# A change to a kernel

A Trainium2 kernel in raw Bass. Each change is traced through the code before it is run; then its result is given, and at the end why.

## The inputs

From the reference program:

~~~python
kernel_name = 'mk_vit_tower_d1_tok_img256_r4_9300f0'
~~~

The reference program's inputs, by name, type and shape:

~~~text
x: float32 [4, 1, 1024, 64]
L0_tok_d_gamma_batched: float32 [1024, 1024]
L0_tok_Wq: float32 [64, 64]
L0_tok_bq: float32 [64]
L0_tok_Wk: float32 [64, 64]
L0_tok_bk: float32 [64]
L0_tok_Wv: float32 [64, 64]
L0_tok_bv: float32 [64]
L0_tok_Wo: float32 [64, 64]
L0_tok_bo: float32 [64]
L0_tok_prelu_a: float32 []
L0_attn_Wx: float32 [64, 128]
L0_attn_bx: float32 [128]
L0_attn_Wbc: float32 [64, 256]
L0_attn_bbc: float32 [256]
L0_attn_Wd: float32 [64, 128]
L0_attn_bd: float32 [128]
L0_attn_Wy: float32 [128, 64]
L0_attn_by: float32 [64]
L0_ffn_gate_w: float32 [64, 16]
L0_ffn_gate_b: float32 [16]
L0_ffn_w1: float32 [16, 64, 128]
L0_ffn_w2: float32 [16, 64, 128]
L0_ffn_w3: float32 [16, 128, 64]
~~~

## The kernel

This version passes the check below. Parts that the changes do not touch are left out, as marked.

~~~python
from contextlib import ExitStack
import concourse.bass as bass
from concourse import mybir
F32 = mybir.dt.float32
F32R = mybir.dt.float32r
BF16 = mybir.dt.bfloat16
I32 = mybir.dt.int32
ALU = mybir.AluOpType
ACT = mybir.ActivationFunctionType
AX_X = mybir.AxisListType.X
PE_ENGINE = mybir.EngineType.PE
P = 128
NB, T, D = 4, 1024, 64
CH = 128
NE, HID = 16, 128
HALVES, UNITS = 2, 4
BH = NB // HALVES
CW = T // 2
JT = T // P
UT = BH * CW // P
HT = 2 * UT
STEPS = JT
BLOCKS = BH * T * 2 // P + NE
GB = 4
GROUPS = BLOCKS // GB
EPS = 1e-5
# ... lines 27 to 36 stand in the diff
        def sem(name):
            return ctx.enter_context(nc.semaphore(name))
        slots_dram = [nc.dram_tensor(f"slots{h}", [BLOCKS * P, 2 * D], F32).ap() for h in range(HALVES)]
        results_dram = [nc.dram_tensor(f"results{h}", [BLOCKS * P, D], F32).ap() for h in range(HALVES)]
        x_raw = sb("x_raw", [P, NB * T])
# ... lines 42 to 45 left out
        mixed = sb("mixed", [P, 2, BH, CW])
        ret = sb("ret", [P, CW])
        h = sb("h", [P, HALVES, HT, D])
        centered = sb("centered", [P, 2, UT, D])
        squares = sb("squares", [P, 2, UT, D])
# ... lines 51 to 53 left out
        ssm_rows = sb("ssm_rows", [P, UT, 2 * D])
        ffn_rows = sb("ffn_rows", [P, HALVES, HT, 2 * D])
        ssm_in = sb("ssm_in", [P, BH, CW], F32R)
        gate_in = sb("gate_in", [P, BH, CW], F32R)
        keep = sb("keep", [P, 2, CW])
        take = sb("take", [P, 2, CW])
        xb = sb("xb", [P, 2, CW])
        cb = sb("cb", [P, 2, CW])
        drive = take
        state = sb("state", [P, BH, 2, CW])
        read = cb
# ... lines 65 to 75 stand in the diff
        ones = sb("ones", [P, P], BF16)
        rank_of = sb("rank_of", [P, NE])
        not_first = sb("not_first", [P, NE, HT])
        ones16 = sb("ones16", [P, NE])
        block_no = sb("block_no", [1, BLOCKS])
        iota_i = sb("iota_i", [P, BLOCKS], I32)
        zeros = sb("zeros", [P, 256])
# ... lines 83 to 92 stand in the diff
        n_blocks = sb("n_blocks", [P, NE])
        blocks_to = sb("blocks_to", [P, NE])
        first_slot = sb("first_slot", [P, NE])
# ... lines 96 to 102 stand in the diff
        expd = sb("expd", [P, HALVES, HT])
        den = sb("den", [P, HALVES, HT])
        weight = sb("weight", [P, HALVES, HT, 2])
# ... lines 106 to 113 left out
        res = over_dg(4 * wide, narrow, D)
        w3_sb = place[:, 4 * wide + narrow:4 * wide + narrow + NE * D]
# ... lines 116 to 128 stand in the diff
        consts_pool = sem("consts_pool")
        consts = sem("consts")
        w_split_hi, w_split = sem("w_split_hi"), sem("w_split")
# ... lines 132 to 137 stand in the diff
        var_done = [sem("var1"), sem("var2")]
        std_done = [sem("std1"), sem("std2")]
        norm_done = [sem("norm1"), sem("norm2")]
        high_done = [sem("high1"), sem("high2")]
        rows_done = [sem("rows1"), sem("rows2")]
        turned = [sem("turned1"), sem("turned2")]
        in_done = [sem("in1"), sem("in2")]
        db_done, xc_done, sig_done, b_read = sem("db_done"), sem("xc_done"), sem("sig_done"), sem("b_read")
        xb_done, cb_done = sem("xb_done"), sem("cb_done")
        u_done, scan_done, read_done = sem("u_done"), sem("scan_done"), sem("read_done")
        wy_done, h2_done = sem("wy_done"), sem("h2_done")
        gate_done, logits_done = sem("gate_done"), sem("logits_done")
        chosen_done, count_done, count_read = sem("chosen_done"), sem("count_done"), sem("count_read")
        slot_done, owner_done, diff_done, exp_done = sem("slot_done"), sem("owner_done"), sem("diff_done"), sem("exp_done")
        w12_hi_done, w12_lo_done = sem("w12_hi_done"), sem("w12_lo_done")
# ... lines 153 to 155 left out
        hid_done, silu_done, act_done = sem("hid_done"), sem("silu_done"), sem("act_done")
        aturned, ain_done = sem("aturned"), sem("ain_done")
        res_done, res_read = sem("res_done"), sem("res_read")
        stored = [sem("stored0"), sem("stored1")]
        gathered = [sem(f"gathered{i}") for i in range(HALVES * COMBINES)]
        combined = sem("combined")
        out_done = sem("out_done")
        dve_step = sem("dve_step")
# ... lines 164 to 183 stand in the diff
                    sp.dma_start(dg[:, th, 2 * jj:2 * jj + 2, :],
# ... lines 185 to 191 stand in the diff
            sp.wait_ge(consts, 1)
            for hh in range(HALVES):
                flat = slots_dram[hh].rearrange("(p a z c) e -> p a z (c e)", p=P, a=ZEROINGS, c=2)
# ... lines 195 to 202 stand in the diff
                n = hh * GROUPS + g
                if g == 0:
                    sp.wait_ge(scattered[hh], 16 * 2 * HT)
                if n >= 2:
                    sp.wait_ge(sturned, n - 1)
# ... lines 208 to 233 left out
        def _(pool):
            n = [0]
            def link(ins):
                n[0] += 1
                ins.then_inc(consts_pool, 1)
                pool.wait_ge(consts_pool, n[0])
# ... lines 240 to 252 left out
            link(pool.iota(iota_i[:, :], [[1, BLOCKS]], 0, 0))
            pool.tensor_copy(block_no[:, :], iota_i[0:1, :]).then_inc(consts, 1)
            pool.wait_ge(scores_done, UNITS * STEPS)
# ... lines 256 to 262 stand in the diff
                pool.wait_ge(slot_done, hh + 1)
                for i in range(HT):
# ... lines 265 to 268 left out
            def gather(hh):
                n0 = hh * GROUPS
                for s in range(2):
# ... lines 272 to 277 stand in the diff
                            pool.indirect_dma_start(
                                out=back_v[:, hh, i, k, :], out_offset=None, in_=results_dram[hh],
                                in_offset=bass.IndirectOffsetOnAxis(ap=slot_i[:, hh, i, k:k + 1], axis=0)
# ... lines 281 to 286 left out
        def _(s):
            def projections(hh):
                for use in range(2, 10):
                    b, kind, th = (use - 2) // 4, (use - 2) % 4 // 2, use % 2
                    s.wait_ge(proj_done, 10 * hh + use + 1)
                    dst = qk[:, hh, 1 if kind == 0 else 0, b * T + th * CW:b * T + (th + 1) * CW]
                    s.activation(dst, ring[:, use % 4, :], ACT.Identity,
                                 bias=vec[:, (BK if kind == 0 else BQ):(BK if kind == 0 else BQ) + 1]).then_inc(proj_high, 1)
            def norm_squares(which, u):
                s.wait_ge(center[which], u + 1)
                if u >= 1:
                    s.wait_ge(var_done[which], u)
                s.activation(squares[:, which], centered[:, which], ACT.Square).then_inc(squared[which], 1)
            def norm_std(which, u):
                s.wait_ge(var_done[which], u + 1)
                s.activation(stats[:, which, 3, :], stats[:, which, 2, :], ACT.Sqrt, scale=1.0 / D,
                             bias=eps[:, 0:1]).then_inc(std_done[which], 1)
            def rows_of(which, u):
                hh, c = unit_of(u)
                return ssm_rows[:, :, :] if which == 0 else ffn_rows[:, hh, c * UT:(c + 1) * UT, :]
            def norm_high(which, u):
# ... lines 308 to 313 stand in the diff
                for b in range(BH):
                    s.wait_ge(turned[which], 2 * u + b + 1)
                    if u >= 1:
                        if which == 0:
                            s.wait_ge(xc_done, 2 * u)
                        else:
                            s.wait_ge(gate_done, u)
                    s.activation(dst[:, b, :], (bank6, bank7)[b][:, :], ACT.Copy).then_inc(in_done[which], 1)
            def sigmoids(u, b):
                w = 2 * u + b
                s.wait_ge(db_done, w + 1)
                if w >= 2:
# ... lines 326 to 331 stand in the diff
                if w >= 2:
                    s.wait_ge(u_done, w - 1)
                    s.wait_ge(wy_done, u)
# ... lines 335 to 341 stand in the diff
                    if b == BH:
                        s.wait_ge(proj_done, 10)
                    c = b % BH * T
                    s.activation(x_parts[:, c:c + T], x_raw[:, b * T:(b + 1) * T], ACT.Copy).then_inc(x_high, 1)
            x_highs(0)
# ... lines 347 to 393 stand in the diff
                    s.wait_ge(hid_done, n - 1)
                s.activation(slots_t[:, n % 2].rearrange("p n c -> p (n c)"), ring[:, 0, :], ACT.Copy).then_inc(sin_done, 1)
# ... lines 396 to 415 left out
        def _(pe):
            def split_product(dst, moving, lo_col, n, last=True):
# ... lines 418 to 424 stand in the diff
                    if use >= 4:
                        pe.wait_ge(proj_free, 10 * hh + use - 3)
                    if use < 2:
                        b = use
                        pe.wait_ge(x_split, hh * BH + b + 1)
                        for j in range(JT):
                            x0 = b * T + j * P
                            for part, w in enumerate((w_hi, w_lo)):
                                mm = pe.matmul(ring[:, use, j * D:(j + 1) * D], x_parts[:, x0:x0 + P],
# ... lines 434 to 439 left out
            def scores(u, j):
                m = u * STEPS + j
                hh, th = unit_of(u)
                if j == 0:
                    pe.wait_ge(proj_free, 10 * hh + 10)
                if m >= 2:
                    pe.wait_ge(mixed_done, m - 1)
                for b in range(BH):
                    for part in range(2):
                        mm = pe.matmul(ring[:, 2 * (m % 2) + b, :], qk[:, hh, 1 + part, b * T + j * P:b * T + (j + 1) * P],
                                       qk[:, hh, 0, b * T + th * CW:b * T + (th + 1) * CW],
                                       start=part == 0, stop=part == 1)
                mm.then_inc(scores_done, 1)
            def pv(u, j):
                m = u * STEPS + j
                hh, th = unit_of(u)
                pe.wait_ge(mixed_done, m + 1)
                if j == 0 and u >= 1:
                    pe.wait_ge(ret_done, u)
                for b in range(BH):
# ... lines 460 to 487 stand in the diff
                    mm.then_inc(turned[which], 1)
            def delta_and_b(u, b):
                w = 2 * u + b
                pe.wait_ge(in_done[0], 2 * u + 2)
# ... lines 492 to 513 stand in the diff
                    mm = pe.matmul(bank5[:, i * D:(i + 1) * D], read[:, b, t * P:(t + 1) * P], wy_sb[:, :],
# ... lines 515 to 566 stand in the diff
                pe.wait_ge(ld_slots[n % 2], 16 * (n // 2 + 1))
                if n >= 1:
                    pe.wait_ge(sin_done, n)
                for k in range(GB):
                    mm = pe.transpose(ring[:, 0, k * P:(k + 1) * P], slots[:, n % 2, k, :], ident[:, :])
                mm.then_inc(sturned, 1)
# ... lines 573 to 619 left out
        def _(dve):
            steps = [0]
            def link(ins):
                steps[0] += 1
                ins.then_inc(dve_step, 1)
                dve.wait_ge(dve_step, steps[0])
            def row_of(c0, n, shape):
                return row[:, c0:c0 + n].unsqueeze(1).broadcast_to(shape)
            def x_lows(hh):
                for b in range(hh * BH, (hh + 1) * BH):
                    dve.wait_ge(x_high, b + 1)
                    c = slice(b % BH * T, (b % BH + 1) * T)
                    dve.tensor_tensor(x_parts[D:P, c], x_raw[D:P, b * T:(b + 1) * T], x_parts[D:P, c],
                                      ALU.subtract).then_inc(x_split, 1)
# ... lines 634 to 648 left out
            def mix_step(u, j):
                m = u * STEPS + j
                hh, th = unit_of(u)
                if u < 2 and j % 2 == 0:
                    dve.wait_ge(load_of_dg(th, j), 16)
                dve.wait_ge(scores_done, m + 1)
                if m >= 2:
                    dve.wait_ge(pv_done, m - 1)
                dve.tensor_tensor(mixed[:, m % 2], ring[:, 2 * (m % 2):2 * (m % 2) + 2, :],
                                  dg[:, th, j, :].unsqueeze(1).broadcast_to([P, BH, CW]), ALU.mult).then_inc(mixed_done, 1)
            def unit_h(u):
                hh, c = unit_of(u)
                return h[:, hh, c * UT:(c + 1) * UT, :]
# ... lines 662 to 672 stand in the diff
                hu = unit_h(u)
                link(dve.tensor_reduce(stats[:, which, 0, :], hu, AX_X, ALU.add))
                link(dve.tensor_scalar(stats[:, which, 1, :], stats[:, which, 0, :], -1.0 / D, None, ALU.mult))
                dve.tensor_tensor(centered[:, which], hu, stats[:, which, 1, :].unsqueeze(2).broadcast_to([P, UT, D]),
                                  ALU.add).then_inc(center[which], 1)
# ... lines 678 to 680 left out
            def norm_scale(which, u):
# ... lines 682 to 685 left out
                dve.tensor_tensor(normed[:, which], centered[:, which],
                                  stats[:, which, 4, :].unsqueeze(2).broadcast_to([P, UT, D]), ALU.mult).then_inc(norm_done[which], 1)
            def norm_low(which, u):
                hh, c = unit_of(u)
# ... lines 690 to 703 stand in the diff
                dve.wait_ge(u_done, w + 1)
                start = 0.0 if c == 0 else state[:, b, 0, CW - 1:CW]
                dve.tensor_tensor_scan(state[:, b, c, :], keep[:, w % 2, :], drive[:, w % 2, :], start,
                                       ALU.mult, ALU.add).then_inc(scan_done, 1)
                dve.wait_ge(scan_done, w + 1)
                dve.wait_ge(cb_done, w + 1)
                dve.tensor_tensor(read[:, b, :], state[:, b, c, :], cb[:, w % 2, :], ALU.mult).then_inc(read_done, 1)
            def residual(u):
                hu = unit_h(u)
                dve.wait_ge(wy_done, u + 1)
                dve.tensor_tensor(hu, bank5[:, :].rearrange("p (i d) -> p i d", d=D), hu, ALU.add).then_inc(h2_done, 1)
                dve.wait_ge(h2_done, u + 1)
                link(dve.tensor_tensor(hu, hu, row_of(RY, D, [P, UT, D]), ALU.add))
# ... lines 717 to 726 stand in the diff
                for k in range(2):
                    link(dve.tensor_reduce(best[:, hh, k, :], lg, AX_X, ALU.max))
# ... lines 729 to 732 left out
                    if k == 0:
                        link(dve.scalar_tensor_tensor(out=lg, in0=top[:, 0], scalar=-3e38, in1=lg,
# ... lines 735 to 740 stand in the diff
                link(dve.tensor_tensor_scan(counts_to[:, :, :].rearrange("p e i -> p (e i)"),
# ... lines 742 to 758 left out
            def owners(hh):
                link(dve.tensor_tensor(owner[:, :, :], blocks_to[0:1, :].unsqueeze(1).broadcast_to([1, BLOCKS, NE]),
                                       block_no[:, :].unsqueeze(2).broadcast_to([1, BLOCKS, NE]), ALU.is_le))
                link(dve.tensor_reduce(owner_f[:, :], owner[:, :, :], AX_X, ALU.add))
                link(dve.tensor_scalar(owner_f[:, :], owner_f[:, :], float(NE - 1), None, ALU.min))
                dve.tensor_copy(owner_i[:, hh, :], owner_f[:, :]).then_inc(owner_done, 1)
            def weights(hh):
                dve.wait_ge(exp_done, hh + 1)
                link(dve.tensor_scalar(den[:, hh, :], expd[:, hh, :], 1.0, None, ALU.add))
# ... lines 768 to 818 stand in the diff
                dve.wait_ge(silu_done, n + 1)
# ... lines 820 to 822 left out
                dve.tensor_tensor(act[:, n % 2], h2, silu[:, n % 2], ALU.mult).then_inc(act_done, 1)
# ... lines 824 to 842 left out
def kernel(**inputs):
# ... lines 844 to 846 left out
    def a(name):
        return np.asarray(inputs[name])
    def both(m):
        return np.concatenate([m, m], axis=0)
# ... lines 851 to 867 stand in the diff
    nc = bacc.Bacc("TRN2", target_bir_lowering=False, num_devices=1)
# ... lines 869 to 873 left out
~~~

## The check

Each version is built for the chip and then run in the instruction-level simulator with its race detector on. The run must end, and the outputs must be finite and agree with the reference within bounds. A version can fail by a data race, a semaphore race, a deadlock, NaN or inf, wrong values, a read of memory that it has not written, or a refusal by the build. The simulator fills memory that was never written with NaN and refuses most reads of bytes that still belong to an earlier tile.

## Change 1, to the kernel above

~~~diff
--- before.py
+++ after.py
@@ -27,10 +27,24 @@
 ZEROINGS = 4
 LAST_TILES = 4
 COMBINES = HT // LAST_TILES
-Q0, K0, V0, X0, B0, C0, D0, G0, WCOLS = 0, 128, 256, 320, 448, 576, 704, 832, 848
+Q0, K0, X0, B0, C0, D0, G0, V0, WCOLS = 0, 128, 256, 384, 512, 640, 768, 784, 848
 BQ, BK, BX, BB, BC, BD, PRELU, NVEC = 0, 1, 2, 3, 4, 5, 6, 7
-RV, RO, RY, RG, NROW = 0, 64, 128, 192, 208
-def build_layer(nc, xT, dgT, wproj, vecs, rows, wo, wy, w12, w3, out):
+RO, RY, RG, RV, NROW = 0, 64, 128, 144, 208
+VW, VB, VO, VCOLS = 0, 128, 256, 320
+K_NORM1 = 2
+K_TURN1 = 6
+K_SSM = 7
+K_OUT = 12
+K_NORM2 = 13
+K_TURN2 = 19
+K_GATE = 20
+K_CHOOSE = 21
+K_COUNT = 22
+K_PLACE = 23
+K_OWNER = 24
+SLOTS = UNITS * STEPS + K_OWNER + 1
+W12_SLOTS = [33, 34, 36, 38]
+def build_layer(nc, xT, dgT, wproj, vecs, rows, wvo, wy, w12, w3, out):
     with ExitStack() as ctx:
         def sb(name, shape, dt=F32):
             return ctx.enter_context(nc.sbuf_tensor(name, shape, dt))
@@ -65,11 +79,11 @@
         w_raw = mixed[:, :, :, :].rearrange("p a b n -> p (a b n)")[:, 0:WCOLS]
         w_hi = sb("w_hi", [P, WCOLS], F32R)
         w_lo = sb("w_lo", [P, WCOLS], F32R)
+        gate_w = sb("gate_w", [P, 2 * NE], F32R)
         vec = sb("vec", [P, NVEC])
         neg_bd = sb("neg_bd", [P, 1])
         eps = sb("eps", [P, 1])
         row = sb("row", [P, NROW])
-        wo_sb = sb("wo_sb", [P, D])
         wy_sb = sb("wy_sb", [P, D])
         ident = sb("ident", [P, P])
         before = sb("before", [P, P], BF16)
@@ -83,10 +97,9 @@
         logits = sb("logits", [P, HT, NE])
         best = sb("best", [P, HALVES, 2, HT])
         top = sb("top", [P, 2, HT, NE])
-        spare = [buf[:, 1].rearrange("p i d -> p (i d)") for buf in (centered, squares)]
-        r_a, slot = (spare[1][:, k * HT * NE:(k + 1) * HT * NE].rearrange("p (i e) -> p i e", e=NE) for k in range(2))
-        counts, counts_to = (spare[0][:, k * HT * NE:(k + 1) * HT * NE].rearrange("p (e i) -> p e i", i=HT)
-                             for k in range(2))
+        r_a, slot = (x_raw[:, k * HT * NE:(k + 1) * HT * NE].rearrange("p (i e) -> p i e", e=NE) for k in range(2))
+        counts, counts_to = (x_raw[:, k * HT * NE:(k + 1) * HT * NE].rearrange("p (e i) -> p e i", i=HT)
+                             for k in range(2, 4))
         r_b = sb("r_b", [P, HT])
         chosen = sb("chosen", [P, HT, NE], BF16)
         n_int = sb("n_int", [P, NE], I32)
@@ -96,7 +109,7 @@
         offset = counts_to
         slot_f = sb("slot_f", [P, HT, 2])
         slot_i = sb("slot_i", [P, HALVES, HT, 2], I32)
-        owner = centered[0:1].rearrange("p a i d -> p (a i d)")[:, 0:BLOCKS * NE].rearrange("p (n e) -> p n e", e=NE)
+        owner = x_raw[0:1, 4 * HT * NE:4 * HT * NE + BLOCKS * NE].rearrange("p (n e) -> p n e", e=NE)
         owner_f = sb("owner_f", [1, BLOCKS])
         owner_i = sb("owner_i", [1, HALVES, BLOCKS], I32)
         diff = sb("diff", [P, HALVES, HT])
@@ -116,13 +129,17 @@
         slots_t = qk[:, 0, 2, 0:wide].rearrange("p (s n c) -> p s n c", s=2, c=P)
         w12_hi = qk[:, 0, 0:2, :].rearrange("p a n -> p (a n)")
         w12_lo = qk[:, 1, 0:2, :].rearrange("p a n -> p (a n)")
+        w12_stage = x_raw[:, BH * T:NB * T].rearrange("p (s n) -> p s n", s=2)
         back_v = x_raw[:, :].rearrange("p (h i k d) -> p h i k d", h=HALVES, k=2, d=D)
+        wvo_sb = mixed[0:D, 1, 1, 0:VCOLS]
+        bb = ssm_rows[:, :, :].rearrange("p i c -> p (i c)").rearrange("p (s n) -> p s n", s=2)
         ring = ctx.enter_context(nc.psum_tensor("ring", [P, 4, CW], F32))
         acc = ctx.enter_context(nc.psum_tensor("acc", [P, CW], F32))
         bank5 = ctx.enter_context(nc.psum_tensor("bank5", [P, CW], F32))
         bank6 = ctx.enter_context(nc.psum_tensor("bank6", [P, CW], F32))
         bank7 = ctx.enter_context(nc.psum_tensor("bank7", [P, CW], F32))
-        ld_w, ld_vec, ld_wo, ld_wy, ld_w3, ld_w12 = (sem(f"ld_{n}") for n in ("w", "vec", "wo", "wy", "w3", "w12"))
+        ld_w, ld_vec, ld_wo, ld_wy, ld_w3 = (sem(f"ld_{n}") for n in ("w", "vec", "wo", "wy", "w3"))
+        ld_w12 = [sem(f"ld_w12_{i}") for i in range(4)]
         ld_x = [sem(f"ld_x{i}") for i in range(NB)]
         ld_dg = [sem(f"ld_dg{i}") for i in range(8)]
         zeroed = sem("zeroed")
@@ -132,6 +149,8 @@
         x_high, x_split = sem("x_high"), sem("x_split")
         proj_done, proj_high, proj_free = sem("proj_done"), sem("proj_high"), sem("proj_free")
         scores_done, mixed_done, pv_done, ret_done = sem("scores_done"), sem("mixed_done"), sem("pv_done"), sem("ret_done")
+        gate_w_done = sem("gate_w_done")
+        vo_done, bb_done, b_done = sem("vo_done"), sem("bb_done"), sem("b_done")
         y_done, y_read = sem("y_done"), sem("y_read")
         center = [sem("center1"), sem("center2")]
         squared = [sem("squared1"), sem("squared2")]
@@ -164,20 +183,18 @@
         block = ctx.enter_context(nc.Block())
         def unit_of(u):
             return u // 2, u % 2
-        def cycle(g):
-            return (g if g < UNITS else None, g - 1 if 0 <= g - 1 < UNITS else None,
-                    g - 2 if 0 <= g - 2 < UNITS else None)
         def load_of_dg(th, j):
             return ld_dg[4 * th + j // 2]
         @block.sync
         def _(sp):
-            sp.dma_start(w_raw[:, :], wproj).then_inc(ld_w, 16)
-            sp.dma_start(vec[:, :], vecs).then_inc(ld_vec, 16)
-            sp.dma_start(row[:, :], rows).then_inc(ld_vec, 16)
+            sp.dma_start(w_raw[:, 0:V0], wproj).then_inc(ld_w, 16)
+            sp.dma_start(wvo_sb, wvo).then_inc(ld_wo, 16)
             def load_x(b):
                 for r in (0, D):
                     sp.dma_start(x_raw[r:r + D, b * T:(b + 1) * T], xT[b]).then_inc(ld_x[b], 16)
             load_x(0)
+            sp.dma_start(vec[:, :], vecs).then_inc(ld_vec, 16)
+            sp.dma_start(row[:, 0:RV], rows).then_inc(ld_vec, 16)
             load_x(1)
             for th in range(2):
                 for jj in range(4):
@@ -185,7 +202,6 @@
                                  dgT[2 * jj * P:(2 * jj + 2) * P, th * CW:(th + 1) * CW]
                                  .rearrange("(a p) t -> p a t", p=P)).then_inc(ld_dg[4 * th + jj], 16)
                 if th == 0:
-                    sp.dma_start(wo_sb[:, :], wo).then_inc(ld_wo, 16)
                     sp.dma_start(wy_sb[:, :], wy).then_inc(ld_wy, 16)
                     load_x(2)
                     load_x(3)
@@ -195,8 +211,11 @@
                 for i in range(ZEROINGS):
                     sp.dma_start(flat[:, i], zeros[:, :].unsqueeze(1).broadcast_to([P, flat.shape[2], 256])).then_inc(zeroed, 16)
             sp.wait_ge(x_split, NB)
-            for r in (0, D):
-                sp.dma_start(x_raw[r:r + D, :], w12).then_inc(ld_w12, 16)
+            for i in range(4):
+                if i >= 2:
+                    sp.wait_ge(w12_lo_done, i - 1)
+                for r in (0, D):
+                    sp.dma_start(w12_stage[r:r + D, i % 2, :], w12[:, i * 1024:(i + 1) * 1024]).then_inc(ld_w12[i], 16)
             sp.wait_ge(mixed_done, UNITS * STEPS)
             sp.dma_start(w3_sb[:, :], w3).then_inc(ld_w3, 16)
             def load_slots(hh, g):
@@ -256,7 +275,7 @@
             for i in range(4):
                 c = slice(i * 1024, (i + 1) * 1024)
                 pool.wait_ge(w12_hi_done, i + 1)
-                pool.tensor_tensor(w12_lo[:, c], x_raw[:, c], w12_hi[:, c], ALU.subtract).then_inc(w12_lo_done, 1)
+                pool.tensor_tensor(w12_lo[:, c], w12_stage[:, i % 2, :], w12_hi[:, c], ALU.subtract).then_inc(w12_lo_done, 1)
             def scatter(hh):
                 pool.wait_ge(zeroed, 16 * HALVES * ZEROINGS)
                 pool.wait_ge(rows_done[1], 2 * hh + 2)
@@ -272,6 +291,7 @@
                     pool.wait_ge(stored[s], 16 * ((n0 + GROUPS) // 2))
                 if hh == 0:
                     pool.wait_ge(w12_lo_done, 4)
+                    pool.wait_ge(owner_done, HALVES)
                 for m in range(COMBINES):
                     for i in range(m * LAST_TILES, (m + 1) * LAST_TILES):
                         for k in range(2):
@@ -308,6 +328,7 @@
                 s.wait_ge(norm_done[which], u + 1)
                 if which == 0 and u >= 1:
                     s.wait_ge(turned[0], 2 * u)
+                    s.wait_ge(b_read, 2 * u)
                 s.activation(rows_of(which, u)[:, :, 0:D].bitcast(F32R), normed[:, which], ACT.Copy).then_inc(high_done[which], 1)
             def take_turned(which, u):
                 dst = ssm_in if which == 0 else gate_in
@@ -326,6 +347,9 @@
                     s.wait_ge(scan_done, w - 1)
                 s.activation(take[:, w % 2, :], bank6[:, :], ACT.Sigmoid, bias=vec[:, BD:BD + 1]).then_inc(sig_done, 1)
                 s.activation(keep[:, w % 2, :], bank6[:, :], ACT.Sigmoid, scale=-1.0, bias=neg_bd[:, 0:1]).then_inc(sig_done, 1)
+                s.wait_ge(b_done, w + 1)
+                s.wait_ge(turned[0], 2 * u + 2)
+                s.activation(bb[:, b, :], bank7[:, :], ACT.Identity, bias=vec[:, BB:BB + 1]).then_inc(bb_done, 1)
             def x_and_c(u, b):
                 w = 2 * u + b
                 s.wait_ge(xc_done, w + 1)
@@ -335,7 +359,12 @@
                 s.activation(xb[:, w % 2, :], bank7[:, :], ACT.Identity, bias=vec[:, BX:BX + 1]).then_inc(xb_done, 1)
                 s.activation(cb[:, w % 2, :], bank6[:, :], ACT.Identity, bias=vec[:, BC:BC + 1]).then_inc(cb_done, 1)
             s.wait_ge(ld_w, 16)
-            s.activation(w_hi[:, :], w_raw[:, :], ACT.Copy).then_inc(w_split_hi, 1)
+            s.activation(w_hi[:, 0:V0], w_raw[:, 0:V0], ACT.Copy).then_inc(w_split_hi, 1)
+            s.wait_ge(w_split, 1)
+            s.activation(gate_w[:, 0:NE], w_hi[:, G0:G0 + NE].bitcast(F32), ACT.Copy)
+            s.activation(gate_w[:, NE:2 * NE], w_lo[:, G0:G0 + NE].bitcast(F32), ACT.Copy).then_inc(gate_w_done, 1)
+            s.wait_ge(vo_done, 1)
+            s.activation(w_hi[:, V0:V0 + D], acc[:, 0:D], ACT.Copy).then_inc(w_split_hi, 1)
             def x_highs(hh):
                 for b in range(hh * BH, (hh + 1) * BH):
                     s.wait_ge(ld_x[b], 32)
@@ -347,47 +376,51 @@
             s.wait_ge(ld_vec, 32)
             projections(0)
             s.wait_ge(consts, 1)
-            for g in range(UNITS + 2):
-                mix, first, second = cycle(g)
-                if g == 1:
+            def take_y(u):
+                s.wait_ge(pv_done, (u + 1) * STEPS)
+                if u >= 1:
+                    s.wait_ge(y_done, u)
+                s.activation(ret[:, :], acc[:, :], ACT.Copy).then_inc(ret_done, 1)
+            def w12_high(i):
+                s.wait_ge(ld_w12[i], 32)
+                s.wait_ge(scores_done, 2 * STEPS)
+                c = slice(i * 1024, (i + 1) * 1024)
+                s.activation(w12_hi[:, c], w12_stage[:, i % 2, :], ACT.Copy).then_inc(w12_hi_done, 1)
+            for m in range(SLOTS):
+                if m == 2 * STEPS:
+                    projections(1)
+                for u in range(UNITS):
+                    k = m - (u + 1) * STEPS
+                    if k == K_NORM2 + 1:
+                        norm_squares(1, u)
+                    if k == K_NORM2 + 2:
+                        norm_std(1, u)
+                    if k == K_NORM2 + 3:
+                        norm_high(1, u)
+                    if k == K_TURN2:
+                        take_turned(1, u)
+                    if k == 0:
+                        take_y(u)
+                    if k == K_NORM1:
+                        norm_squares(0, u)
+                    if k == K_NORM1 + 1:
+                        norm_std(0, u)
+                    if k == K_NORM1 + 2:
+                        norm_high(0, u)
+                    if k == K_TURN1:
+                        take_turned(0, u)
+                    if k in (K_SSM, K_SSM + 2):
+                        sigmoids(u, (k - K_SSM) // 2)
+                    if k in (K_SSM + 1, K_SSM + 3):
+                        x_and_c(u, (k - K_SSM) // 2)
+                    if k == K_COUNT and u % 2 == 1:
+                        hh = u // 2
+                        s.wait_ge(diff_done, hh + 1)
+                        s.activation(expd[:, hh, :], diff[:, hh, :], ACT.Exp).then_inc(exp_done, 1)
+                if m == STEPS:
                     x_highs(1)
-                if g == 2:
-                    projections(1)
-                if second is not None:
-                    norm_squares(1, second)
-                if first is not None:
-                    norm_squares(0, first)
-                if second is not None:
-                    norm_std(1, second)
-                if first is not None:
-                    norm_std(0, first)
-                if second is not None:
-                    norm_high(1, second)
-                if first is not None:
-                    norm_high(0, first)
-                if second is not None:
-                    take_turned(1, second)
-                if first is not None:
-                    take_turned(0, first)
-                    sigmoids(first, 0)
-                    x_and_c(first, 0)
-                    sigmoids(first, 1)
-                    x_and_c(first, 1)
-                if g == 2:
-                    s.wait_ge(ld_w12, 32)
-                    s.wait_ge(scores_done, 2 * STEPS)
-                    for i in range(4):
-                        c = slice(i * 1024, (i + 1) * 1024)
-                        s.activation(w12_hi[:, c], x_raw[:, c], ACT.Copy).then_inc(w12_hi_done, 1)
-                if second is not None and second % 2 == 1:
-                    hh = second // 2
-                    s.wait_ge(diff_done, hh + 1)
-                    s.activation(expd[:, hh, :], diff[:, hh, :], ACT.Exp).then_inc(exp_done, 1)
-                if mix is not None:
-                    s.wait_ge(pv_done, (mix + 1) * STEPS)
-                    if mix >= 1:
-                        s.wait_ge(y_done, mix)
-                    s.activation(ret[:, :], acc[:, :], ACT.Copy).then_inc(ret_done, 1)
+                if m in W12_SLOTS:
+                    w12_high(W12_SLOTS.index(m))
             def take_slots(n):
                 s.wait_ge(sturned, n + 1)
                 if n >= 2:
@@ -418,7 +451,7 @@
                 pe.matmul(dst, w_hi[:, lo_col:lo_col + n], moving, start=True, stop=False)
                 return pe.matmul(dst, w_lo[:, lo_col:lo_col + n], moving, start=False, stop=True)
             def projections(hh):
-                pe.wait_ge(w_split, 1)
+                pe.wait_ge(w_split, 2)
                 if hh:
                     pe.wait_ge(mixed_done, 2 * STEPS)
                 for use in range(10):
@@ -460,28 +493,25 @@
                     mm = pe.matmul(acc[b * D:(b + 1) * D, :], v[:, hh, b, j, :], mixed[:, m % 2, b, :],
                                    start=j == 0, stop=j == JT - 1)
                 mm.then_inc(pv_done, 1)
-            def y_product(u):
+            def turn_y(u):
                 pe.wait_ge(ret_done, u + 1)
-                if u == 0:
-                    pe.wait_ge(ld_wo, 16)
-                else:
-                    pe.wait_ge(h2_done, u)
-                    pe.wait_ge(xb_done, 2 * u)
-                for i in range(UT):
-                    b, t = i % BH, i // BH
-                    mm = pe.matmul((bank5, bank7)[b][:, t * D:(t + 1) * D], ret[b * D:(b + 1) * D, t * P:(t + 1) * P],
-                                   wo_sb[b * D:(b + 1) * D, :], start=True, stop=True)
+                pe.wait_ge(y_read, u)
+                if u >= 2:
+                    pe.wait_ge(h2_done, u - 1)
+                for t in range(UT // BH):
+                    mm = pe.transpose(bank5[:, t * P:(t + 1) * P], ret[:, t * P:(t + 1) * P], ident[:, :])
                 mm.then_inc(y_done, 1)
             def turn_rows(which, u):
                 hh, c = unit_of(u)
                 rows_ = ssm_rows[:, :, :] if which == 0 else ffn_rows[:, hh, c * UT:(c + 1) * UT, :]
                 pe.wait_ge(rows_done[which], u + 1)
-                if which == 0 and u >= 1:
-                    pe.wait_ge(in_done[1], 2 * u)
-                pe.wait_ge(y_read, 2 * min(u + 1 + which, UNITS))
-                if which == 1:
-                    pe.wait_ge(xb_done, 2 * u + 2)
-                    pe.wait_ge(cb_done, 2 * u + 2)
+                latest = u if which == 0 else min(u + 2, UNITS)
+                pe.wait_ge(xb_done, 2 * latest)
+                pe.wait_ge(cb_done, 2 * latest)
+                before_ = u - 1 if which == 0 else u
+                if before_ >= 1:
+                    pe.wait_ge(in_done[1], 2 * before_)
+                    pe.wait_ge(logits_done, before_)
                 for b in range(BH):
                     for t in range(UT // BH):
                         mm = pe.transpose((bank6, bank7)[b][:, t * P:(t + 1) * P], rows_[:, t * BH + b, :], ident[:, :])
@@ -492,22 +522,22 @@
                 if b == 1:
                     pe.wait_ge(cb_done, w)
                     pe.wait_ge(xb_done, w)
-                split_product(bank6[:, :], ssm_in[:, b, :], D0, CH)
-                split_product(bank7[:, :], ssm_in[:, b, :], B0, CH).then_inc(db_done, 1)
+                split_product(bank6[:, :], ssm_in[:, b, :], D0, CH).then_inc(db_done, 1)
+                split_product(bank7[:, :], ssm_in[:, b, :], B0, CH).then_inc(b_done, 1)
             def x_and_c(u, b):
                 w = 2 * u + b
-                pe.wait_ge(b_read, w + 1)
-                split_product(bank7[:, :], ssm_in[:, b, :], X0, CH)
                 pe.wait_ge(sig_done, 2 * w + 2)
-                split_product(bank6[:, :], ssm_in[:, b, :], C0, CH).then_inc(xc_done, 1)
+                split_product(bank6[:, :], ssm_in[:, b, :], C0, CH)
+                pe.wait_ge(bb_done, w + 1)
+                split_product(bank7[:, :], ssm_in[:, b, :], X0, CH).then_inc(xc_done, 1)
             def ssm_out(u):
                 if u == 0:
                     pe.wait_ge(ld_wy, 16)
-                    pe.wait_ge(y_read, 2)
-                else:
-                    pe.wait_ge(logits_done, u)
-                    if u % 2 == 0:
-                        pe.wait_ge(count_read, u // 2)
+                pe.wait_ge(y_read, min(u + 2, UNITS))
+                if u >= 1:
+                    pe.wait_ge(h2_done, u)
+                if u == UNITS - 1:
+                    pe.wait_ge(count_read, 1)
                 pe.wait_ge(read_done, 2 * u + 2)
                 for i in range(UT):
                     b, t = i % BH, i // BH
@@ -515,52 +545,51 @@
                                    start=True, stop=True)
                 mm.then_inc(wy_done, 1)
             def gate(u):
+                pe.wait_ge(gate_w_done, 1)
                 pe.wait_ge(in_done[1], 2 * u + 2)
-                pe.wait_ge(y_read, 2 * min(u + 2, UNITS))
-                pe.wait_ge(h2_done, u + 1)
                 for i in range(UT):
                     b, t = i % BH, i // BH
-                    for part, w in enumerate((w_hi, w_lo)):
-                        mm = pe.matmul(bank5[:, i * NE:(i + 1) * NE], gate_in[:, b, t * P:(t + 1) * P],
-                                       w[:, G0:G0 + NE], start=part == 0, stop=part == 1)
+                    mm = pe.matmul(bank6[:, i * 2 * NE:(i + 1) * 2 * NE], gate_in[:, b, t * P:(t + 1) * P],
+                                   gate_w[:, :], start=True, stop=True)
                 mm.then_inc(gate_done, 1)
             def count(hh):
                 pe.wait_ge(chosen_done, hh + 1)
+                pe.wait_ge(h2_done, 3 + hh)
                 picked = chosen[:, :, :].rearrange("p i e -> p (i e)")
                 pe.matmul(bank5[:, 0:HT * NE], before[:, :], picked, start=True, stop=True)
                 pe.matmul(bank5[:, HT * NE:2 * HT * NE], ones[:, :], picked, start=True, stop=True).then_inc(count_done, 1)
+            pe.wait_ge(ld_wo, 16)
+            pe.matmul(acc[:, 0:D], wvo_sb[:, VW:VW + P], wvo_sb[:, VO:VO + D], start=True, stop=True)
+            pe.matmul(acc[:, D:2 * D], wvo_sb[:, VB:VB + P], wvo_sb[:, VO:VO + D], start=True, stop=True).then_inc(vo_done, 1)
             projections(0)
             pe.wait_ge(consts, 1)
-            for g in range(UNITS + 2):
-                mix, first, second = cycle(g)
-                if g == 2:
+            for m in range(SLOTS):
+                if m == 2 * STEPS:
                     projections(1)
-                for j in range(STEPS):
-                    if mix is not None:
-                        scores(mix, j)
-                        if j >= 1:
-                            pv(mix, j - 1)
-                    if j == 0 and second is not None:
-                        ssm_out(second)
-                    if j == 0 and first is not None:
-                        y_product(first)
-                    if j == 4 and second is not None:
-                        turn_rows(1, second)
-                    if j == 4 and first is not None:
-                        turn_rows(0, first)
-                    if j == 5 and second is not None:
-                        gate(second)
-                    if j == 5 and first is not None:
-                        delta_and_b(first, 0)
-                    if j == 6 and second is not None and second % 2 == 1:
-                        count(second // 2)
-                    if j == 6 and first is not None:
-                        x_and_c(first, 0)
-                        delta_and_b(first, 1)
-                    if j == 7 and first is not None:
-                        x_and_c(first, 1)
-                if mix is not None:
-                    pv(mix, JT - 1)
+                if m < UNITS * STEPS:
+                    scores(m // STEPS, m % STEPS)
+                    if m % STEPS >= 1:
+                        pv(m // STEPS, m % STEPS - 1)
+                for u in range(UNITS):
+                    k = m - (u + 1) * STEPS
+                    if k == K_GATE:
+                        gate(u)
+                    if k == K_TURN2:
+                        turn_rows(1, u)
+                    if k == K_OUT:
+                        ssm_out(u)
+                    if k in (K_SSM, K_SSM + 2):
+                        delta_and_b(u, (k - K_SSM) // 2)
+                    if k in (K_SSM + 1, K_SSM + 3):
+                        x_and_c(u, (k - K_SSM) // 2)
+                    if k == K_TURN1:
+                        turn_rows(0, u)
+                    if k == 0:
+                        turn_y(u)
+                    if k == K_COUNT and u % 2 == 1:
+                        count(u // 2)
+                if m < UNITS * STEPS and m % STEPS == STEPS - 1:
+                    pv(m // STEPS, STEPS - 1)
             experts = {}
             def turn_slots(hh, g):
                 n = hh * GROUPS + g
@@ -662,11 +691,9 @@
             def prelu(u):
                 dve.wait_ge(y_done, u + 1)
                 hu = unit_h(u)
-                for b in range(BH):
-                    dve.tensor_tensor(hu.rearrange("p (t b) d -> p t b d", b=BH)[:, :, b, :],
-                                      (bank5, bank7)[b][:, 0:UT // BH * D].rearrange("p (t d) -> p t d", d=D),
-                                      row_of(RO, D, [P, UT // BH, D]), ALU.add).then_inc(y_read, 1)
-                dve.wait_ge(y_read, 2 * u + 2)
+                dve.tensor_tensor(hu, bank5[:, :].rearrange("p (i d) -> p i d", d=D), row_of(RO, D, [P, UT, D]),
+                                  ALU.add).then_inc(y_read, 1)
+                dve.wait_ge(y_read, u + 1)
                 link(dve.tensor_scalar(prelu_neg, hu, 0.0, vec[:, PRELU:PRELU + 1], ALU.min, ALU.mult))
                 link(dve.scalar_tensor_tensor(out=hu, in0=hu, scalar=0.0, in1=prelu_neg, op0=ALU.max, op1=ALU.add))
             def norm_center(which, u):
@@ -690,14 +717,12 @@
                 rows_ = ssm_rows[:, :, :] if which == 0 else ffn_rows[:, hh, c * UT:(c + 1) * UT, :]
                 dve.wait_ge(high_done[which], u + 1)
                 dve.tensor_tensor(rows_[:, :, D:2 * D], normed[:, which], rows_[:, :, 0:D], ALU.subtract).then_inc(rows_done[which], 1)
-            def ssm_b(u, b):
-                w = 2 * u + b
-                dve.wait_ge(sig_done, 2 * w + 2)
-                dve.scalar_tensor_tensor(out=drive[:, w % 2, :], in0=bank7[:, :], scalar=vec[:, BB:BB + 1],
-                                         in1=take[:, w % 2, :], op0=ALU.add, op1=ALU.mult).then_inc(b_read, 1)
-            def ssm_scan(u, b):
+            def ssm(u, b):
                 w = 2 * u + b
                 _, c = unit_of(u)
+                dve.wait_ge(sig_done, 2 * w + 2)
+                dve.wait_ge(bb_done, w + 1)
+                dve.tensor_tensor(drive[:, w % 2, :], bb[:, b, :], take[:, w % 2, :], ALU.mult).then_inc(b_read, 1)
                 dve.wait_ge(xb_done, w + 1)
                 dve.wait_ge(b_read, w + 1)
                 dve.tensor_tensor(drive[:, w % 2, :], drive[:, w % 2, :], xb[:, w % 2, :], ALU.mult).then_inc(u_done, 1)
@@ -717,10 +742,11 @@
             def take_logits(u):
                 hh, c = unit_of(u)
                 dve.wait_ge(gate_done, u + 1)
-                dve.tensor_tensor(logits[:, c * UT:(c + 1) * UT, :],
-                                  bank5[:, 0:UT * NE].rearrange("p (i e) -> p i e", e=NE),
-                                  row_of(RG, NE, [P, UT, NE]), ALU.add).then_inc(logits_done, 1)
-            def route(hh):
+                parts = bank6[:, 0:2 * UT * NE].rearrange("p (i a e) -> p i a e", a=2, e=NE)
+                lg = logits[:, c * UT:(c + 1) * UT, :]
+                link(dve.tensor_tensor(lg, parts[:, :, 0, :], row_of(RG, NE, [P, UT, NE]), ALU.add))
+                dve.tensor_tensor(lg, parts[:, :, 1, :], lg, ALU.add).then_inc(logits_done, 1)
+            def choose(hh):
                 full = [P, HT, NE]
                 lg = logits[:, :, :]
                 dve.wait_ge(logits_done, 2 * hh + 2)
@@ -735,6 +761,7 @@
                                                       op0=ALU.mult, op1=ALU.add))
                 dve.tensor_tensor(chosen[:, :, :], top[:, 0], top[:, 1], ALU.add).then_inc(chosen_done, 1)
                 dve.tensor_tensor(diff[:, hh, :], best[:, hh, 1, :], best[:, hh, 0, :], ALU.subtract).then_inc(diff_done, 1)
+            def place_tokens(hh):
                 dve.wait_ge(count_done, hh + 1)
                 in_tile = bank5[:, HT * NE:2 * HT * NE].rearrange("p (i e) -> p e i", e=NE)
                 link(dve.tensor_copy(counts[:, :, :], in_tile))
@@ -768,51 +795,45 @@
                 link(dve.reciprocal(weight[:, hh, :, 0], den[:, hh, :]))
                 link(dve.tensor_tensor(weight[:, hh, :, 1], expd[:, hh, :], weight[:, hh, :, 0], ALU.mult))
             dve.wait_ge(w_split_hi, 1)
-            dve.tensor_tensor(w_lo[:, :], w_raw[:, :], w_hi[:, :], ALU.subtract).then_inc(w_split, 1)
+            dve.tensor_tensor(w_lo[:, 0:V0], w_raw[:, 0:V0], w_hi[:, 0:V0], ALU.subtract).then_inc(w_split, 1)
+            dve.wait_ge(w_split_hi, 2)
+            dve.tensor_tensor(w_lo[:, V0:V0 + D], acc[:, 0:D], w_hi[:, V0:V0 + D], ALU.subtract).then_inc(w_split, 1)
+            link(dve.tensor_copy(row[:, RV:RV + D], acc[:, D:2 * D]))
             x_lows(0)
             dve.wait_ge(ld_vec, 32)
             link(dve.tensor_scalar(neg_bd[:, :], vec[:, BD:BD + 1], -1.0, None, ALU.mult))
             projections(0)
             dve.wait_ge(consts, 1)
-            for g in range(UNITS + 2):
-                mix, first, second = cycle(g)
-                if g == 2:
+            for m in range(SLOTS):
+                if m == 2 * STEPS:
                     projections(1)
-                for j in range(STEPS):
-                    if mix is not None:
-                        mix_step(mix, j)
-                    if g == 1 and j == 0:
-                        x_lows(1)
-                    if j == 0 and second is not None:
-                        residual(second)
-                    if j == 0 and first is not None:
-                        prelu(first)
-                    for u, which in ((second, 1), (first, 0)):
-                        if u is None:
-                            continue
-                        if j == 1:
+                if m < UNITS * STEPS:
+                    mix_step(m // STEPS, m % STEPS)
+                for u in range(UNITS):
+                    k = m - (u + 1) * STEPS
+                    for which, k0 in ((1, K_NORM2), (0, K_NORM1 - 1)):
+                        if k == k0:
+                            (residual if which else prelu)(u)
+                        if k == k0 + 1:
                             norm_center(which, u)
-                        if j == 2:
+                        if k == k0 + 2:
                             norm_var(which, u)
-                        if j == 3:
+                        if k == k0 + 3:
                             norm_scale(which, u)
-                    if j == 3:
-                        for u, which in ((second, 1), (first, 0)):
-                            if u is not None:
-                                norm_low(which, u)
-                    if j == 5 and second is not None:
-                        take_logits(second)
-                    if j == 5 and first is not None:
-                        ssm_b(first, 0)
-                    if j == 6 and second is not None and second % 2 == 1:
-                        route(second // 2)
-                    if j == 6 and first is not None:
-                        ssm_scan(first, 0)
-                        ssm_b(first, 1)
-                    if j == 7 and first is not None:
-                        ssm_scan(first, 1)
-                    if j == 7 and second is not None and second % 2 == 1:
-                        owners(second // 2)
+                        if k == k0 + 4:
+                            norm_low(which, u)
+                    if k in (K_SSM + 2, K_SSM + 4):
+                        ssm(u, (k - K_SSM) // 2 - 1)
+                    if k == K_GATE:
+                        take_logits(u)
+                    if k == K_CHOOSE and u % 2 == 1:
+                        choose(u // 2)
+                    if k == K_PLACE and u % 2 == 1:
+                        place_tokens(u // 2)
+                    if k == K_OWNER and u % 2 == 1:
+                        owners(u // 2)
+                if m == STEPS:
+                    x_lows(1)
             weights(0)
             weights(1)
             def gated(n):
@@ -851,17 +872,19 @@
     wq, wk, wbc = a("L0_tok_Wq"), a("L0_tok_Wk"), a("L0_attn_Wbc")
     n = wbc.shape[1] // 2
     bbc = a("L0_attn_bbc")
-    wproj = both(np.concatenate([wq, wq, wk, wk, a("L0_tok_Wv"), a("L0_attn_Wx"), wbc[:, :n], wbc[:, n:],
+    wproj = both(np.concatenate([wq, wq, wk, wk, a("L0_attn_Wx"), wbc[:, :n], wbc[:, n:],
                                  a("L0_attn_Wd"), a("L0_ffn_gate_w")], axis=1))
     vecs = np.stack([both(a("L0_tok_bq")), both(a("L0_tok_bk")), a("L0_attn_bx"), bbc[:n], bbc[n:], a("L0_attn_bd"),
                      np.broadcast_to(a("L0_tok_prelu_a"), (P,))], axis=1)
-    rows = np.broadcast_to(np.concatenate([a("L0_tok_bv"), a("L0_tok_bo"), a("L0_attn_by"), a("L0_ffn_gate_b")]), (P, NROW))
+    rows = np.broadcast_to(np.concatenate([a("L0_tok_bo"), a("L0_attn_by"), a("L0_ffn_gate_b")]), (P, RV))
+    wv_t = a("L0_tok_Wv").T
+    wvo = np.concatenate([wv_t, wv_t, np.broadcast_to(a("L0_tok_bv")[:, None], (D, P)), a("L0_tok_Wo")], axis=1)
     w12 = np.concatenate([a("L0_ffn_w1"), a("L0_ffn_w2")], axis=2).transpose(1, 0, 2).reshape(D, -1)
     arrays = {
         "xT": a("x").reshape(NB, T, D).transpose(0, 2, 1),
         "dgT": a("L0_tok_d_gamma_batched").T,
         "wproj": wproj, "vecs": vecs, "rows": rows,
-        "wo": both(a("L0_tok_Wo")), "wy": a("L0_attn_Wy"), "w12": w12,
+        "wvo": wvo, "wy": a("L0_attn_Wy"), "w12": w12,
         "w3": a("L0_ffn_w3").transpose(1, 0, 2).reshape(HID, -1),
     }
     arrays = {k: np.ascontiguousarray(m) for k, m in arrays.items()}
~~~

### Trace

1. Hunks in order.
- Constants: weight columns are reordered (V0=784, WCOLS=848), rows become RO/RY/RG/RV at 0/64/128/144, and slot offsets `K_*`, `SLOTS`, `W12_SLOTS` appear.
- Buffers: `gate_w` is added and `wo_sb` dropped. `r_a`, `slot`, `counts`, `counts_to`, `owner` move into `x_raw`; `w12_stage`, `wvo_sb` (in `mixed`) and `bb` (in `ssm_rows`) are new.
- Semaphores: four `ld_w12`, plus `gate_w_done`, `vo_done`, `bb_done`, `b_done`.
- SP: shorter `wproj`, `wvo` load, w12 in four staged pieces. Pool: reads the stage; gather waits on `owner_done`.
- ACT: `b_read` wait, `bb` copy, weight prologue, slot loop.
- PE: `w_split` 2, `turn_y`, new waits in `turn_rows`, `delta_and_b`, `x_and_c`, `ssm_out`, `gate`, `count`, a prologue and the slot loop.
- DVE: one-read `prelu`, merged `ssm`, two-step logits, `route` split in two, prologue, slot loop.
- Host: `wproj` without Wv, new `rows` and `wvo`.

2. Host layout. `wproj` is 128+128+128+128+128+128+16 = 784 = V0, in the order Q,K,X,B,C,D,G. `rows` is 64+64+16 = 144 = RV, loaded to `row[:, 0:RV]`; RV+64 = 208 = NROW. `wvo` is 64+64+128+64 = 320 = VCOLS. Matmul gives lhsT.T @ rhs, so `wvo_sb[:, VW:VW+P]` (Wv transposed, twice) by Wo gives Wv·Wo on both partition halves, and the `VB` columns give bv·Wo on every partition. Folding Wo into V is algebraically right, since the mix is linear. Closed.

3. Does `wvo_sb` collide with `w_raw`? `mixed` is 2048 columns: `w_raw` uses 0:848 (loaded to 784), `wvo_sb` uses 1536:1856. The first overwrite of it is mix step m=1, after `scores_done` 2, which PE raises after the vo products; TensorE matmuls complete in program order. No later read of `w_raw` touches 784:848: both splits stop at V0. Closed.

4. Prologue cycle? ACT: `w_hi[0:V0]`, wait `w_split` 1, `gate_w`, wait `vo_done`, `w_hi[V0:]`. DVE: wait `w_split_hi` 1, `w_lo`, wait 2, `w_lo[V0:]`, copy `row[RV:]`. PE: `ld_wo`, vo products, then `pe.wait_ge(w_split, 2)`. No cycle. `acc` is read by ACT, then by DVE after `w_split_hi` 2, so no bank collision; PE rewrites `acc` only after `mixed_done` 1, later on DVE than the linked copy. The two start=True products occupy disjoint columns and each is a group of one, so cleared bits do no harm. `gate_w` re-reads `w_hi` after `w_split` 1, which implies `w_split_hi` 1. Its first copy has no increment, but the second on ACT's strict FIFO raises `gate_w_done`. Closed.

5. `x_raw` aliases. UT=8, HT=16, BLOCKS=48, HT*NE=256: r_a 0:256, slot 256:512, counts 512:768, counts_to 768:1024, owner 1024:1792, stage 2048:4096. Disjoint. Batches 0 and 1 were last read by `x_lows(0)` on DVE, itself after ACT's `x_high`. Gather overwrites all of `x_raw`; it waits `w12_lo_done` 4 and `owner_done` 2, and DVE's last `owners` follows both `place_tokens`. Closed.

6. Stage ring: pieces 2 and 3 wait `w12_lo_done` 1 and 2, so Pool, and ACT through `w12_hi_done`, have finished that slot. Piece 0 waits `x_split` 4. Each load has its own semaphore and a full 32. Can it hang? Pool waits `scores_done` 32, reached in PE slot 31; ACT takes pieces at slots 33, 34, 36, 38. ACT slot 36 needs piece 2, which needs Pool's piece 0, which needs slot 33. No cycle. `w12_hi` covers half 0 of `qk`, guarded by `scores_done` 16.

7. Bank 5 timeline (slot 8(u+1)+k): `turn_y` 8,16,24,32; `prelu` 9,17,25,33; `ssm_out` 20,28,36,44; `residual` 21,29,37,45; `count` 38,54; `place_tokens` 39,55.
- `turn_y(2)` waits `h2_done` 1 (slot 21) and `y_read` 2 (17). `turn_y(3)` waits `h2_done` 2 (29).
- `ssm_out(0)` waits `y_read` 2; `ssm_out(2)` waits `y_read` 4 (33) and `h2_done` 2.
- `count(0)` waits `h2_done` 3 (37). `ssm_out(3)` waits `count_read` 1 (39). `count(1)` waits `h2_done` 4 (45).
Every reuse follows its reader and every wait points to an earlier slot. The increment line of `count_read` is left out. Transposed columns are (t, b, d), matching i = t*BH+b in `h`.

8. Banks 6 and 7, residues mod 8: turn0 6, delta 7, xc 0, delta 1, xc 2, turn1 3, gate 4.
- `turn_rows(1,u)` at 8u+27 follows `x_and_c(u+1,1)` at 8u+26: `latest`=u+2, so `xb_done` and `cb_done` 2(u+2) cover it. It also waits `logits_done` u.
- `turn_rows(0,u)` at 8u+14 follows `gate(u-2)` at 8u+12: `logits_done` u-1 covers it, `xb_done` and `cb_done` 2u cover xc(u-1).
- `delta_and_b(u,0)` waits `in_done[0]` 2u+2; b=1 waits xb/cb w.
- `x_and_c`: bank6 after `sig_done` 2w+2, bank7 after `bb_done` w+1; `xc_done` is on the last product.
- `gate` waits both evacuations; 8*32 = 256 columns fit the bank. Each logits add takes one PSUM operand, and the link orders the second.
Closed.

9. `bb` over `ssm_rows`. The write waits `turned[0]` 2u+2, so PE has read the rows. The next `norm_high(0,u)` waits `b_read` 2u: both reads of unit u-1. DVE's low half follows `high_done`. 8*128 = 1024 = 2*512. Closed. `read` aliases `cb`: ACT's rewrite waits `wy_done` u, and `ssm_out(u-1)` at 8u+12 precedes 8u+16.

10. Could slots deadlock across engines? Residue 0, m=24: PE scores(24), x_and_c(1,0), turn_y(2). ACT norm_high(1,0), x_and_c(1,0), take_y(2), the last waiting `pv_done` 24 from the end of slot 23. DVE mix(24), then scale of unit 0. `turn_y` waits on ACT in the same slot, and ACT there waits only on PE work issued before it. Residue 3: turn1 waits rows from k=17 and xb from the previous slot. Residue 4: take_logits waits that slot's gate, which waits ACT's previous slot. At m=16 all three enter `projections(1)`; `x_highs(1)` and `x_lows(1)` closed slot 8. pv(u,0) at 8u+1 waits take_y(u-1) of slot 8u. The final slot is 56 = 32+24, so `owners(1)` runs. No cycle.

11. Split routing: `choose(0)` 37, `place_tokens(0)` 39, `take_logits(2)` 44, `choose(1)` 53. `logits`, `top`, `chosen` are not rewritten between; `choose(1)` follows DVE's `count_done` 1. `counts` no longer sits in `centered`, which units 2 and 3 still use. The definition of `prelu_neg` is left out, so its bytes are not traced. SBUF shrinks: 256 bytes out, 128 in.

12. Weighing: no fault was found. The riskiest new access is `bb` written over `ssm_rows`, closed by `s.wait_ge(turned[0], 2 * u + 2)` and `s.wait_ge(b_read, 2 * u)`. The residual doubt lies in left-out aliases and the long wait lattice. The forecast is a pass.

Verdict before the run: it passes the check (chance of passing: 83 in 100).

### Result

The version passed the check.

## Why change 1 passed

A near version deadlocked:

~~~text
DeadlockException: Deadlock detected!
simulate(): machine quiescent with 22 timeline(s) still parked — deadlock:
  core 0 I-1727: parked on SemWait { wait: SyncWait { sync_type: semaphore, id: 169, ant_name: Some("h2_done"), wait_mode: sem_ge_imm, wait_value: Some(3), wait_reg: None }, receive_overhead_ns: 29 }
  core 0 I-253: parked on SemWait { wait: SyncWait { sync_type: semaphore, id: 179, ant_name: Some("w12_hi_done"), wait_mode: sem_ge_imm, wait_value: Some(4), wait_reg: None }, receive_overhead_ns: 35 }
[cut]
~~~

From that version to this one:

~~~diff
--- before.py
+++ after.py
@@ -39,6 +39,9 @@
 K_TURN2 = 19
 K_GATE = 20
-K_ROUTE = 21
-SLOTS = UNITS * STEPS + K_ROUTE + 2
+K_CHOOSE = 21
+K_COUNT = 22
+K_PLACE = 23
+K_OWNER = 24
+SLOTS = UNITS * STEPS + K_OWNER + 1
 W12_SLOTS = [33, 34, 36, 38]
 def build_layer(nc, xT, dgT, wproj, vecs, rows, wvo, wy, w12, w3, out):
@@ -411,5 +414,5 @@
                     if k in (K_SSM + 1, K_SSM + 3):
                         x_and_c(u, (k - K_SSM) // 2)
-                    if k == K_ROUTE + 1 and u % 2 == 1:
+                    if k == K_COUNT and u % 2 == 1:
                         hh = u // 2
                         s.wait_ge(diff_done, hh + 1)
@@ -584,5 +587,5 @@
                     if k == 0:
                         turn_y(u)
-                    if k == K_ROUTE and u % 2 == 1:
+                    if k == K_COUNT and u % 2 == 1:
                         count(u // 2)
                 if m < UNITS * STEPS and m % STEPS == STEPS - 1:
@@ -744,5 +747,5 @@
                 link(dve.tensor_tensor(lg, parts[:, :, 0, :], row_of(RG, NE, [P, UT, NE]), ALU.add))
                 dve.tensor_tensor(lg, parts[:, :, 1, :], lg, ALU.add).then_inc(logits_done, 1)
-            def route(hh):
+            def choose(hh):
                 full = [P, HT, NE]
                 lg = logits[:, :, :]
@@ -759,4 +762,5 @@
                 dve.tensor_tensor(chosen[:, :, :], top[:, 0], top[:, 1], ALU.add).then_inc(chosen_done, 1)
                 dve.tensor_tensor(diff[:, hh, :], best[:, hh, 1, :], best[:, hh, 0, :], ALU.subtract).then_inc(diff_done, 1)
+            def place_tokens(hh):
                 dve.wait_ge(count_done, hh + 1)
                 in_tile = bank5[:, HT * NE:2 * HT * NE].rearrange("p (i e) -> p e i", e=NE)
@@ -823,7 +827,9 @@
                     if k == K_GATE:
                         take_logits(u)
-                    if k == K_ROUTE and u % 2 == 1:
-                        route(u // 2)
-                    if k == K_ROUTE + 1 and u % 2 == 1:
+                    if k == K_CHOOSE and u % 2 == 1:
+                        choose(u // 2)
+                    if k == K_PLACE and u % 2 == 1:
+                        place_tokens(u // 2)
+                    if k == K_OWNER and u % 2 == 1:
                         owners(u // 2)
                 if m == STEPS:
~~~

The easiest break is bank 5 in slot 37. `count(0)` overwrites bank 5, so PE waits `pe.wait_ge(h2_done, 3 + hh)`, that is 3, raised by `residual(2)` at 24+13 = 37 on DVE. In the DVE loop unit 1 is visited before unit 2.

In the near version K_ROUTE = 21 put `route(0)` at 16+21 = 37, before `residual(2)` in program order. `route` contained `dve.wait_ge(count_done, hh + 1)`. PE waited for `h2_done` 3, and DVE waited for `count_done` 1 ahead of the instruction that raises it. I-1727, parked on `h2_done` 3, is likely that `count`. I-253, on `w12_hi_done` 4, is a follower: ACT's last `w12_high` sits in slot 38, behind `norm_squares(1, 2)`, which needs `center` from the stuck DVE.

Now `choose(0)` in slot 37 ends at `diff_done` without that wait, `residual(2)` follows, `count(0)` runs in slot 38 and `place_tokens(0)` in 39. For the second half, `h2_done` 4 comes in slot 45, before `count(1)` in 54. The rule comes from the code: each engine's waits stand in program order, so DVE must not wait on a PE result that needs a later DVE instruction. The message agrees.

On a chip. No chip run of this version is shown, and a pass in the simulator leaves that open.

The trace in hindsight. The forecast was right. Step 7 decided it: "`count(0)` waits `h2_done` 3 (37)", with `count` in 38 and `place_tokens` in 39. It did not note that `choose(0)` and `residual(2)` share slot 37 on DVE, which is where the near version broke.

Step 7 is false in "every wait points to an earlier slot": `turn_y` waits `ret_done` from `take_y` in the same slot. Step 10 is false in "ACT there waits only on PE work issued before it": in slot 24 `norm_high(1, 0)` waits `norm_done` from DVE's `norm_scale` in that slot. Neither closes a cycle. Step 1 is false in listing `delta_and_b` among the new waits: its hunk adds no wait, only moves `db_done` to the bank 6 product and puts `b_done` on the bank 7 product.

The pass settles, for the simulator, the wait lattice and the aliases. The unseen `count_read` increment and `prelu_neg` bytes rested on left-out lines.

To carry over. When per-engine work is laid out in numbered slots, check waits between engines in program order inside each slot as well, and split a function whose middle waits on another engine that itself needs a later instruction of the same queue.
